# Position of the list-overflow count within the second layer's loop over node blocks

A Trainium2 kernel in Tile, reviewed for correctness before it was run.

## The reference

~~~python
import numpy as np
import jax
import jax.numpy as jnp
def _softmax(x, axis=-1):
    return jax.nn.softmax(x, axis=axis)
def _gelu(x):
    return jax.nn.gelu(x, approximate=True)
def _silu(x):
    return jax.nn.silu(x)
def _sigmoid(x):
    return jax.nn.sigmoid(x)
def _layernorm(x, axis=-1, eps=1e-5):
    m = jnp.mean(x, axis=axis, keepdims=True)
    v = jnp.var(x, axis=axis, keepdims=True)
    return (x - m) / jnp.sqrt(v + eps)
def _scatter_add(tgt, idx, src, axis=0):
    return tgt.at[idx].add(src)
def _segment_sum(src, seg, n):
    return jax.ops.segment_sum(src, seg, n)
kernel_name = 'mk_adj_resnorm_d2_adj_1024_1dfe27'
def setup_inputs(seed: int = 0):
    np.random.seed(seed)
    _w = jnp.asarray
    def _rec_inputs():
        import jax
        import jax.numpy as jnp
        _gk = jax.random.key(seed)
        x = 7.22e-05 + 1 * jax.random.normal(jax.random.fold_in(_gk, 1), (2708, 1024), jnp.float32)
        _a = jax.random.bernoulli(jax.random.fold_in(_gk, 2), 0.00295421, (2708, 2708))
        _a = jnp.logical_or(_a, jnp.swapaxes(_a, -1, -2))
        _a = jnp.logical_or(_a, jnp.eye(2708, dtype=bool))
        adj = _a.astype(jnp.int32)
        return x, adj
    x, adj = _rec_inputs()
    def _L0_gnn_setup():
        import jax, jax.numpy as jnp
        import numpy as np
        N, D, O = (8192, 1024, 1024)
        key = jax.random.key(seed)
        ks = jax.random.split(key, 6)
        s = 1.0 / np.sqrt(D)
        x = jax.random.normal(ks[0], (N, D), dtype=jnp.float32)
        adj = jax.random.randint(ks[1], (N, N), 0, 2, dtype=jnp.int32)
        Wf = jax.random.normal(ks[2], (D, D), dtype=jnp.float32) * s
        Wg = jax.random.normal(ks[3], (D, D), dtype=jnp.float32) * s
        W = jax.random.normal(ks[4], (D, O), dtype=jnp.float32) * s
        bf = jnp.zeros((D,), dtype=jnp.float32)
        bg = jnp.zeros((D,), dtype=jnp.float32)
        bW = jnp.zeros((O,), dtype=jnp.float32)
        return {'x': x, 'adj': adj, 'Wf': Wf, 'bf': bf, 'Wg': Wg, 'bg': bg, 'W': W, 'bW': bW}
    _L0_gnn_all = _L0_gnn_setup()
    _L0_gnn_in = {k: v for k, v in _L0_gnn_all.items() if k in ('Wf', 'bf', 'Wg', 'bg', 'W', 'bW', )}
    del _L0_gnn_all
    def _L1_gnn_setup():
        import jax, jax.numpy as jnp
        import numpy as np
        N = 8192
        F_IN = 1024
        F_OUT = 1024
        ALPHA = 0.2
        NEG_INF = -9000000000000000.0
        key = jax.random.key(seed)
        k0, k1, k2, k3, k4 = jax.random.split(key, 5)
        input = jax.random.normal(k0, (N, F_IN), dtype=jnp.float32)
        W = jax.random.normal(k1, (F_IN, F_OUT), dtype=jnp.float32) * np.sqrt(2.0 / (F_IN + F_OUT)).astype(np.float32)
        a1 = jax.random.normal(k2, (F_OUT, 1), dtype=jnp.float32) * 0.05
        a2 = jax.random.normal(k3, (F_OUT, 1), dtype=jnp.float32) * 0.05
        adj = jax.random.randint(k4, (N, N), 0, 2, dtype=jnp.int32)
        return {'input': input, 'adj': adj, 'W': W, 'a1': a1, 'a2': a2}
    _L1_gnn_all = _L1_gnn_setup()
    _L1_gnn_in = {k: v for k, v in _L1_gnn_all.items() if k in ('W', 'a1', 'a2', )}
    del _L1_gnn_all
    return {
        "x": x,
        "adj": adj,
        "L0_gnn_Wf": _L0_gnn_in["Wf"],
        "L0_gnn_bf": _L0_gnn_in["bf"],
        "L0_gnn_Wg": _L0_gnn_in["Wg"],
        "L0_gnn_bg": _L0_gnn_in["bg"],
        "L0_gnn_W": _L0_gnn_in["W"],
        "L0_gnn_bW": _L0_gnn_in["bW"],
        "L1_gnn_W": _L1_gnn_in["W"],
        "L1_gnn_a1": _L1_gnn_in["a1"],
        "L1_gnn_a2": _L1_gnn_in["a2"],
    }
def reference(x, adj, L0_gnn_Wf, L0_gnn_bf, L0_gnn_Wg, L0_gnn_bg, L0_gnn_W, L0_gnn_bW, L1_gnn_W, L1_gnn_a1, L1_gnn_a2):
    import jax
    import jax.numpy as jnp
    def _L0_gnn_ref(x, adj, Wf, bf, Wg, bg, W, bW):
        import jax, jax.numpy as jnp
        import numpy as np
        N, D, O = (8192, 1024, 1024)
        NEG = jnp.float32(-9000000000000000.0)
        f = x @ Wf + bf
        g = x @ Wg + bg
        e = jax.nn.relu(f @ g.T)
        scores = jnp.where(adj > 0, e, NEG)
        attention = jax.nn.softmax(scores, axis=1)
        x_W = x @ W + bW
        return attention @ x_W
    def _L1_gnn_ref(input, adj, W, a1, a2):
        import jax, jax.numpy as jnp
        import numpy as np
        N = 8192
        F_IN = 1024
        F_OUT = 1024
        ALPHA = 0.2
        NEG_INF = -9000000000000000.0
        h = input @ W
        f1 = h @ a1
        f2 = h @ a2
        e = jax.nn.leaky_relu(f1 + f2.T, negative_slope=ALPHA)
        neg = jnp.asarray(NEG_INF, dtype=e.dtype)
        scores = jnp.where(adj > 0, e, neg)
        attention = jax.nn.softmax(scores, axis=1)
        h_prime = attention @ h
        return jax.nn.relu(h_prime)
    x = _layernorm(x + _L0_gnn_ref(x, adj, L0_gnn_Wf, L0_gnn_bf, L0_gnn_Wg, L0_gnn_bg, L0_gnn_W, L0_gnn_bW), axis=-1)
    x = _layernorm(x + _L1_gnn_ref(x, adj, L1_gnn_W, L1_gnn_a1, L1_gnn_a2), axis=-1)
    return x
~~~

## The kernel before

This version deadlocked:

~~~text
DeadlockException: Deadlock detected!
Tile pt_11457 (needed by I-11458, InstMatmult from kernel.py::50) is waiting for a slot of tag 'pt' (without tag= or offset=, a tile's tag is its name) of pool 'ps_t' (bufs=2); all of that tag's slots are held by pt_11386, pt_11391.
If the tiles on a line above must be live at the same time, raise bufs= for their tag or give some of them another tag.
  line 1237, in kernel: with _tile.TileContext(nc) as tc:
~~~

Parts that the change does not touch are left out, as marked.

~~~python
from contextlib import ExitStack
import concourse.bass as bass
import concourse.tile as tile
from concourse import mybir
from concourse.masks import make_identity
from concourse._compat import with_exitstack
F32 = mybir.dt.float32
BF16 = mybir.dt.bfloat16
I32 = mybir.dt.int32
AF = mybir.ActivationFunctionType
ALU = mybir.AluOpType
AX = mybir.AxisListType
NEG = -9000000000000000.0
BIG = 3.4028234663852886e38
SLOPE = 0.2
EPS = 1e-5
def split_nodes(n):
    if n % 128 == 0:
        return [128] * (n // 128)
    nb = n // 128 + 1
    for k in range(nb):
        last = n - 128 * (nb - 1 - k) - 112 * k
# ... lines 23 to 25 left out
CAP = 40
NONE = 8192
SORTED = [10] + [7] * 4 + [6] * 13 + [5] * 30 + [4] * 28 + [3] * 9
BLOCKS = [
# ... lines 30 to 38 left out
GROUPS = [84]
# ... lines 40 to 42 left out
TILES = [SORTED[_g] for _g in GROUPS]
class InOrder:
    def __init__(self, tc, engine):
        self.tc, self.engine, self.last = tc, engine, None
    def __getattr__(self, name):
        op = getattr(self.engine, name)
        def run(*args, **kwargs):
            made = self.tc.keep_in_program_order(op(*args, **kwargs))
            if self.last is not None:
                self.tc.add_manual_dep(
# ... lines 53 to 80 left out
def listed_path(ctx, tc, x, adj, Wf, bf, Wg, bg, W, bW, W1, a1, a2, out):
    nc = tc.nc
    P = 128
    N, D = x.shape
    KC = D // P
    H = D // 512
    TW = D + 4
    NB = (N + P - 1) // P
    nsize = [min(P, N - P * b) for b in range(NB)]
    NG = (N + 31) // 32
# ... lines 91 to 94 left out
    QT = CAP // 4
    Q = 4
# ... lines 97 to 101 left out
    const = ctx.enter_context(tc.tile_pool(name="const", bufs=1))
    small = ctx.enter_context(tc.tile_pool(name="small", bufs=3))
    dram = ctx.enter_context(tc.tile_pool(name="dram", bufs=1, space=bass.MemoryType.DRAM))
    ps_t = ctx.enter_context(tc.tile_pool(name="ps_t", bufs=2, space=bass.MemoryType.PSUM))
    ps_m = ctx.enter_context(tc.tile_pool(name="ps_m", bufs=2, space=bass.MemoryType.PSUM))
    ps_s = ctx.enter_context(tc.tile_pool(name="ps_s", bufs=1, space=bass.MemoryType.PSUM))
    LD = dram.tile([N * Q, QT], I32, name="LD")
    T1 = dram.tile([N, TW], F32, name="T1")
    X1S = dram.tile([N, D], F32, name="X1S")
    ident = const.tile([P, P], F32, name="ident")
    make_identity(nc, ident)
    ones = const.tile([P, 1], F32, name="ones")
    nc.gpsimd.memset(ones, 1.0)
    ones3 = const.tile([35, P], BF16, name="ones3")
    nc.gpsimd.memset(ones3, 1.0)
    stack = const.tile([P, 32], F32, name="stack")
    rep = const.tile([P, Q, 32], F32, name="rep")
    quad = const.tile([P, Q], F32, name="quad")
# ... lines 120 to 127 left out
    SL = const.tile([P, NG, QT], I32, name="SL")
    SL0 = const.tile([P, NSL0, QT], I32, name="SL0")
    ids = const.tile([P, NB], I32, name="ids")
    nc.gpsimd.memset(ids[:, 0:1], 0)
    idq = const.tile([P, NG], I32, name="idq")
    flag = const.tile([1, 1], I32, name="flag")
    bad = const.tile([P, 4], F32, name="bad")
    f1 = const.tile([P, NB], F32, name="f1")
    nc.gpsimd.memset(f1, 0.0)
    s0 = const.tile([P, 1], F32, name="s0")
    rows3 = const.tile([35, D], BF16, name="rows3")
    c3, b3 = rows3[0:3], rows3[32:35]
    scores = [const.tile([P, Q, QT], F32, name=f"scores{i}") for i in range(2)]
# ... lines 141 to 146 left out
    wm = ctx.enter_context(tc.tile_pool(name="wm", bufs=1))
    M = wm.tile([P, KC, D], F32, name="M")
    rb = wm.tile([P, D], F32, name="rb")
    u1b = wm.tile([P, D], F32, name="u1b")
    u2b = wm.tile([P, D], F32, name="u2b")
    NSEG, SEG = 20, 136
    NCL = QT + 1
    with tc.tile_pool(name="pre", bufs=1) as pre:
        iota = pre.tile([P, N], F32, name="iota")
        nc.gpsimd.iota(iota, pattern=[[-1, N]], base=NONE, channel_multiplier=0,
                       allow_small_or_imprecise_dtypes=True)
        L = pre.tile([P, NB, CAP], F32, name="L")
        PL = pre.tile([P, NB, Q, QT], I32, name="PL")
        tot = pre.tile([P, NB], F32, name="tot")
        cnt = pre.tile([P, NB], F32, name="cnt")
        cls = pre.tile([P, NB], F32, name="cls")
# ... lines 163 to 165 left out
        none = pre.tile([P, 1], F32, name="none")
        nc.gpsimd.memset(none, float(NONE))
        def ramp(name, count, step, base, dtype=F32, part=0):
            t = pre.tile([P, count], dtype, name=name)
# ... lines 170 to 175 left out
        highs = pre.tile([P, NG], F32, name="highs")
        rows512 = ramp("rows512", NB, 512, 0)
        part4 = ramp("part4", 1, 0, 0, part=4)
        lower = pre.tile([P, P], BF16, name="lower")
# ... lines 180 to 182 left out
        early = pre.tile([P, NB, NB], F32, name="early")
# ... lines 184 to 186 left out
        onesb = pre.tile([P, P], BF16, name="onesb")
        nc.gpsimd.memset(onesb, 1.0)
        qcol = pre.tile([P, 1], F32, name="qcol")
# ... lines 190 to 204 left out
        with tc.tile_pool(name="adjp", bufs=3) as adjp, tc.tile_pool(name="cands", bufs=2) as cands, \
                tc.tile_pool(name="wt", bufs=1) as wt, tc.tile_pool(name="stage", bufs=3) as stage:
            def row_parts(rest, dst):
                for i in range(3):
                    t = pre.tile([1, 512], BF16, name="part", bufs=2)
                    nc.gpsimd.tensor_copy(t, rest)
                    nc.gpsimd.dma_start(dst[i:i + 1], t)
                    if i < 2:
                        nxt = pre.tile([1, 512], F32, name="rest", bufs=3)
                        nc.gpsimd.tensor_tensor(nxt, rest, t, op=ALU.subtract)
                        rest = nxt
            WfT = wt.tile([P, KC, D], F32, name="WfT")
            half_tile = lambda: wt.tile([P, KC, 512], F32, name="halfT", bufs=2)
# ... lines 218 to 222 left out
            def load_weights(upto):
                while len(loaded) < min(upto, len(order)):
                    w, k = order[len(loaded)]
                    t = stage.tile([P, D], F32, name="rows")
# ... lines 227 to 229 left out
            def turned(dst):
# ... lines 231 to 233 left out
                for k0 in range(0, KC, 4):
                    pt = ps_t.tile([P, 4, P], F32, name="pt")
# ... lines 236 to 238 left out
            def weights():
# ... lines 240 to 243 left out
                def m_product(k, h):
                    pm = ps_m.tile([P, H, 512], F32, name="pm")
# ... lines 246 to 249 left out
                def c_product(h):
                    half = slice(h * 512, (h + 1) * 512)
                    pm = ps_m.tile([P, H, 512], F32, name="pm")
# ... lines 253 to 257 left out
                    def take():
                        crow = pre.tile([1, 512], F32, name="rest", bufs=3)
# ... lines 260 to 265 left out
                def u_product(h, wT):
                    half = slice(h * 512, (h + 1) * 512)
                    pm = ps_m.tile([P, H, 512], F32, name="pm")
# ... lines 269 to 279 left out
                four = pre.tile([32, P], F32, name="four")
                for i, v in enumerate((bg, bf, a1, a2)):
                    act.dma_start(four[8 * i:8 * i + 8], v.rearrange("(k p) -> k p" if i < 2 else "(k p) o -> k (p o)", p=P))
                cols = pre.tile([P, 4, KC], F32, name="cols")
# ... lines 284 to 287 left out
                pt = ps_t.tile([P, 4, P], F32, name="pt")
# ... lines 289 to 292 left out
                for k in range(KC):
# ... lines 294 to 298 left out
                    if k in (2, 5):
                        half = slice(k // 3 * 512, k // 3 * 512 + 512)
                        brow = pre.tile([1, 512], F32, name="rest", bufs=3)
# ... lines 302 to 306 left out
                t = pre.tile([P, KC], F32, name="bfbg")
                t1 = pre.tile([P, 1], F32, name="bfbg1")
                nc.vector.scalar_tensor_tensor(t, bfc, 1.0, bgc, op0=ALU.mult, op1=ALU.mult, accum_out=t1)
                pt = ps_t.tile([P, 4, P], F32, name="pt")
# ... lines 311 to 334 left out
            def lists(b):
                n = nsize[b]
                t = adjp.tile([P, N], I32, name="adj")
# ... lines 338 to 342 left out
                cand = cands.tile([P, NSEG, 8], F32, name="cand")
# ... lines 344 to 351 left out
                j2 = cands.tile([P, CAP], F32, name="j2")
                nc.vector.tensor_scalar(j2[:n], L[:n, b, :], 0.0, 0.0, op0=ALU.is_gt, op1=ALU.add,
                                        accum_out=cnt[:n, b:b + 1])
                j3 = cands.tile([P, QT], F32, name="j3")
# ... lines 356 to 376 left out
        eq = pre.tile([P, NB, NCL], F32, name="eq")
        gt = pre.tile([P, NB, NCL], F32, name="gt")
        nc.vector.tensor_tensor(eq, bc(cls, 2, [P, NB, NCL]), bc(classes, 1, [P, NB, NCL]), op=ALU.is_equal)
        nc.vector.tensor_tensor(gt, bc(cls, 2, [P, NB, NCL]), bc(classes, 1, [P, NB, NCL]), op=ALU.is_gt)
        sumb = pre.tile([P, 2, NCL], BF16, name="sumb")
# ... lines 382 to 384 left out
        pt = ps_t.tile([P, 4, P], F32, name="pt")
        pe.matmul(pt[:, 0, :NCL], lower, sumb[:, 0, :], start=True, stop=False)
        pe.matmul(pt[:, 0, :NCL], onesb, sumb[:, 1, :], start=False, stop=True)
        same = pre.tile([P, NB, NB], F32, name="same")
        nc.vector.tensor_tensor(same, bc(cls, 2, [P, NB, NB]), bc(cls, 1, [P, NB, NB]), op=ALU.is_equal)
        nc.vector.tensor_mul(same, same, early)
        rank = pre.tile([P, 2, NB], F32, name="rank")
# ... lines 392 to 394 left out
        ranki = pre.tile([P, NB], I32, name="ranki")
        nc.vector.tensor_add(ranki, rank[:, 0, :], rank[:, 1, :])
        hl = pre.tile([P, 2, NB], I32, name="hl")
        nc.vector.tensor_scalar(hl[:, 0, :], ranki, 5, None, op0=ALU.logical_shift_right)
        nc.vector.tensor_scalar(hl[:, 1, :], ranki, 31, None, op0=ALU.bitwise_and)
        hlf = pre.tile([P, 2, NB], F32, name="hlf")
        nc.vector.tensor_copy(hlf, hl)
        low = pre.tile([P, NB, 32], F32, name="low")
        nc.vector.tensor_tensor(low, bc(hlf[:, 1, :], 2, [P, NB, 32]), bc(lows, 1, [P, NB, 32]), op=ALU.is_equal)
        low4 = pre.tile([P, NB, 2, 32], BF16, name="low4")
        act.activation(low4[:, :, 0, :], low, AF.Copy, scale=part4)
        nc.vector.tensor_tensor(low4[:, :, 1, :], low, bc(rows512, 2, [P, NB, 32]), op=ALU.mult)
        hot = pre.tile([P, NB, NG], BF16, name="hot")
# ... lines 408 to 411 left out
        pt = ps_t.tile([P, 4, P], F32, name="pt")
# ... lines 413 to 416 left out
        at64 = pre.tile([64, NG], F32, name="at64")
        nc.vector.tensor_copy(at64, pt[:64, 0, :NG])
        pt = ps_t.tile([P, 4, P], F32, name="pt")
# ... lines 420 to 426 left out
        t = pre.tile([P, NB], F32, name="badt")
        nc.vector.scalar_tensor_tensor(t, tot, 1.0, cnt, op0=ALU.mult, op1=ALU.not_equal, accum_out=bad[:, 1:2])
        t = pre.tile([P, NB], F32, name="badu")
        nc.vector.tensor_scalar(t, cnt, 0.0, 0.0, op0=ALU.is_equal, op1=ALU.add, accum_out=bad[:, 2:3])
        t = pre.tile([P, NB], F32, name="badv")
        nc.vector.tensor_scalar(t, L[:, :, 0], float(NONE), 0.0, op0=ALU.is_gt, op1=ALU.add,
                                accum_out=bad[:, 3:4])
    def turn(rows, n, dst, halves=False):
        pts = []
        for k0 in range(0, KC, 4):
            pt = ps_t.tile([P, 4, P], F32, name="pt")
# ... lines 438 to 448 left out
    def product(n, xT, w, row=None):
        pm = ps_m.tile([P, H, 512], F32, name="pm")
# ... lines 451 to 458 left out
    def split_product(xT, w, parts, row=None):
        pm = ps_m.tile([P, H, 512], F32, name="pm")
# ... lines 461 to 471 left out
        pm = ps_m.tile([P, H, 512], F32, name="pm")
# ... lines 473 to 486 left out
    def norm(z, n, made=None):
        st = small.tile([P, H, 6], F32, name="bst")
        mv = small.tile([P, 2], F32, name="mv")
# ... lines 490 to 494 left out
        var, r, t = (small.tile([P, 1], F32, name=s) for s in ("var", "rstd", "newton"))
# ... lines 496 to 503 left out
        sh = small.tile([P, 1], F32, name="sh")
# ... lines 505 to 507 left out
    MOST = max(sum(TILES[g] for g in gs) for gs in groups)
# ... lines 509 to 524 left out
    class Layer:
# ... lines 526 to 541 left out
        def soft(self, u):
            sc, shape = u.sc, [P, u.G, u.T]
            mq = small.tile([P, Q], F32, name="mq")
            dve.tensor_reduce(mq[:, :u.G], sc, AX.X, ALU.max)
            m4 = small.tile([32, Q, Q], F32, name="m4")
            for q in range(Q):
                dve.tensor_copy(m4[:, :u.G, q], mq[32 * q:32 * q + 32, :u.G])
            m1 = small.tile([32, Q], F32, name="m1")
# ... lines 550 to 554 left out
            u.st = self.stp.tile([P, MOST, 32], F32, name="st")
# ... lines 556 to 565 left out
            u.rs = small.tile([P, Q], F32, name="rs")
            dve.tensor_reduce(u.rs[:, :u.G], sc, AX.X, ALU.add)
        def sums(self, u, po, hooks, y):
            pt = ps_t.tile([P, 4, P], F32, name="pt")
# ... lines 570 to 574 left out
            ri = small.tile([P, H], F32, name="ri")
# ... lines 576 to 608 left out
    def masked(u):
        o = small.tile([P, Q, QT], F32, name="off")[:, :u.G, :u.T]
# ... lines 611 to 615 left out
    def spread(v, n, name):
        qd = small.tile([P, Q], F32, name=name)
        dve.tensor_scalar(qd[:n], quad[:n], v, None, op0=ALU.mult)
        return qd
    ring = ctx.enter_context(tc.tile_pool(name="ring", bufs=1)).tile([P, R0, TW], F32, name="ring")
    with ExitStack() as s0s:
        new_pool = lambda name, bufs: s0s.enter_context(tc.tile_pool(name=name, bufs=bufs))
        Wt = new_pool("w0", 1).tile([P, KC, D], F32, name="Wt")
        tp, frp = new_pool("tp", 2), new_pool("frp", Q)
        stp, xp, yp, jp = (new_pool(n, 1) for n in ("stp0", "xp", "yp", "jp0"))
        zs = new_pool("zp", 1).tile([P, TW], F32, name="z")
# ... lines 627 to 630 left out
        def load_x(b):
            xb[b] = xp.tile([P, D], F32, name="xb") if b > 0 else zs[:, :D]
            gather(pool, xb[b][:nrows[b]], x, ids[:nrows[b], b:b + 1])
        def dot(a, v, n, col):
            j = jp.tile([P, D], BF16, name="j")
            dve.scalar_tensor_tensor(j[:n], a, 1.0, v[:n], op0=ALU.mult, op1=ALU.mult, accum_out=col)
        def q_dot(b):
            n = nrows[b]
            qs = small.tile([P, 1], F32, name="qs")
            dot(xb[b][:n], rb, n, qs[:n])
            qd[b] = spread(qs[:n], n, "qd")
        def q_spread(b):
            n = nrows[b]
            pt = ps_t.tile([P, 4, P], F32, name="pt")
            pe.matmul(pt[:, 0, :Q], rep[:n], qd.pop(b)[:n], start=True, stop=True)
            yield
            q[b] = small.tile([P, Q], F32, name="q")
            dve.tensor_scalar(q[b], pt[:, 0, :Q], s0, None, op0=ALU.add)
        def x_turn(b):
            xTs[b] = tp.tile([P, KC, P], F32, name="xT")
# ... lines 651 to 654 left out
        def f_small():
            pm = whole(split_product(xTs.pop(0), M, yp.tile([P, D], F32, name="y"), 0))
            Fr[0, 0] = zs[:, :D]
            act.copy(Fr[0, 0], flat(pm))
        def replicate(b, k):
            Fr[b, k] = frp.tile([P, D], F32, name="Fr")
# ... lines 661 to 688 left out
            yield
            dot(z[:n, :D], u2b, n, z[:n, D:D + 1])
            dot(z[:n, :D], u1b, n, f1[:n, b:b + 1])
            yield
            if z is not zs:
                pool.memset(z[:, D + 1:], 0.0)
            scatter(T1[:, :], ids[:m, b:b + 1], z[:m])
        def first_gathers(g0, g1):
            dve.tensor_scalar(SL0[:, g0:g1], SL[:, g0:g1, :], float(N - 1), None, op0=ALU.min)
            lay.gathers()
        load_x(1)
        load_x(0)
        load_lists(1)
        load_lists(0)
        q_dot(1)
        q_dot(0)
        lay.most = len(units[0].tiles)
        first_gathers(1, 5)
        x_turn(1)
        spread0, spread1 = q_spread(0), q_spread(1)
        next(spread1)
        load_x(2)
        load_lists(2)
        lay.most += len(units[1].tiles)
        first_gathers(0, 1)
        x_turn(0)
        f_product(1)
        pool.memset(zs[:, D:], 0.0)
        load_lists(3)
        next(spread0)
        for steps in (spread1, spread0):
            for _ in steps:
                pass
        for k in range(Q):
            Fr[1, k] = frp.tile([P, D], F32, name="Fr")
        for h in range(H):
            c = slice(h * 512, (h + 1) * 512)
            for k in range(Q):
                take = dve.tensor_copy if h > 0 and k == 1 else act.copy
                for p in range(Q):
                    take(Fr[1, k][32 * p:32 * p + 32, c], F[1][32 * k:32 * k + 32, h, :])
        f_small()
        x_turn(2)
        f_product(2)
        act.dma_start(Wt, W.rearrange("(k p) d -> p k d", p=P))
        dots(units[0], 0, len(units[0].tiles))
        lay.most = len(lay.order)
        first_gathers(5, NSL0)
        soft(units[0])
        closing, loaded = iter(()), None
        for k, u in enumerate(units):
            nxt = units[k + 1] if k + 1 < len(units) else None
            b = u.b
            back = seq[k - 1] if k > 0 else None
            ahead = seq[k + 2] if k + 2 < NB else None
            first = k == 0
            po = ps_s.tile([P, H, 512], F32, name="po")
            y[b] = yp.tile([P, D], F32, name="y")
            if back is not None:
                for _ in yTs[back][1]:
                    pass
            reps = list(range(len(nxt.gs))) if nxt is not None and not first else []
            for r in reps[:1]:
                replicate(nxt.b, r)
            next(closing, None)
            if loaded is not None:
                q_dot(loaded)
                loaded = None
            next(closing, None)
            for r in reps[1:3]:
                replicate(nxt.b, r)
            if nxt is None:
                for _ in closing:
                    pass
                load_residual(back)
                Wp[back] = product(P, yTs.pop(back)[0], Wt, 32)
            lay.sums(u, po, {12: [lambda s=closing: [None for _ in s]]}, y[b])
            closing = iter(())
            if ahead is not None and not first:
                x_turn(ahead)
            if k + 3 < NB and not first:
                loaded = seq[k + 3]
                load_x(loaded)
            if back is not None and nxt is not None:
                load_residual(back)
                if back > 0:
                    Wp[back] = product(P, yTs.pop(back)[0], Wt, 32)
                else:
                    Wp[back] = whole(split_product(yTs.pop(back)[0], Wt, frp.tile([P, D], F32, name="Fr"), 32))
            spreading = iter(())
            if ahead is not None and not first:
                spreading = q_spread(ahead)
                next(spreading)
            for r in reps[3:]:
                replicate(nxt.b, r)
            if ahead is not None and not first:
                f_product(ahead)
            if ahead == NB - 1:
                sp.dma_start(M, W1.rearrange("(k p) d -> p k d", p=P))
            yT = tp.tile([P, KC, P], F32, name="xT")
            steps = turn(y[b], nrows[b], yT, halves=True)
            next(steps)
            yTs[b] = yT, steps
            if k + 4 < NB:
                load_lists(seq[k + 4])
            if nxt is not None:
                dots(nxt, 0, len(nxt.tiles))
            for _ in spreading:
                pass
            if nxt is not None:
                soft(nxt)
            if first:
                q_dot(ahead)
                for _ in q_spread(ahead):
                    pass
                loaded = seq[k + 3]
                load_x(loaded)
            if back is not None:
                closing = close(back)
                next(closing)
        b = NB - 1
        load_residual(b)
        for _ in yTs[b][1]:
            pass
        Wp[b] = product(nrows[b], yTs.pop(b)[0], Wt, 32)
        for _ in closing:
            pass
        for _ in close(b):
            pass
    with ExitStack() as s1s:
        new_pool = lambda name, bufs: s1s.enter_context(tc.tile_pool(name=name, bufs=bufs))
        tp, yp, zp, ovp = (new_pool(n, 1) for n in ("tp1", "yp1", "zp1", "ovp"))
        stp = new_pool("stp1", 2)
        x1 = [rb, u1b]
        z1 = [u2b, zp.tile([P, D], F32, name="z1")]
        more = new_pool("ring1", 1).tile([P, R1 - R0, TW], F32, name="more")
        units = cut(R1, Q, range(NB))
        lay = Layer(units, [ring, more], TW, T1[:, :], stp)
        prod, yTs, y = {}, {}, {}
        fq = ovp.tile([P, NB, Q], F32, name="fq")
        f1q = ovp.tile([P, NB, Q], F32, name="f1q")
        dve.tensor_tensor(fq, f1.unsqueeze(2).to_broadcast([P, NB, Q]), quad.unsqueeze(1).to_broadcast([P, NB, Q]),
                          op=ALU.mult)
        pt = ps_t.tile([P, 4, P], F32, name="pt")
        pe.matmul(pt[:, 0, :Q * NB], rep, fq.rearrange("p b q -> p (b q)"), start=True, stop=True)
        dve.tensor_copy(f1q.rearrange("p b q -> p (b q)"), pt[:, 0, :Q * NB])
        def scores1(u):
            for k, g in enumerate(u.gs):
                at = [lay.slots[(u.at + m) % lay.count] for m, tile in enumerate(u.tiles) if tile[0] == k]
                t0 = 0
                while t0 < len(at):
                    t, s = at[t0]
                    step = at[t0 + 1][1] - s if t0 + 1 < len(at) and at[t0 + 1][0] is t else 0
                    c = 1
                    while step > 0 and t0 + c < len(at) and at[t0 + c][0] is t and at[t0 + c][1] == s + c * step:
                        c += 1
                    dve.tensor_scalar(u.sc[:, k, t0:t0 + c], t[:, s:s + (c - 1) * step + 1:max(step, 1), D],
                                      f1q[:, u.b, k:k + 1], None, op0=ALU.add)
                    t0 += c
            dve.scalar_tensor_tensor(u.sc, u.sc, SLOPE, u.sc, op0=ALU.mult, op1=ALU.max)
            dve.tensor_add(u.sc, u.sc, masked(u))
            lay.soft(u)
        def close1(b):
            m, xt, z = valid[b], x1[b % 2], z1[b % 2]
            sp.dma_start(xt[:m], X1S[start[b]:start[b] + m, :])
            pm = prod.pop(b)
            def add(h):
                c = slice(h * 512, (h + 1) * 512)
                dve.scalar_tensor_tensor(z[:m, c], pm[:m, h, :], 0.0, xt[:m, c], op0=ALU.max, op1=ALU.add)
            if b + 1 < NB:
                dve.scalar_tensor_tensor(z[:m], flat(pm)[:m], 0.0, xt[:m], op0=ALU.max, op1=ALU.add)
            for _ in norm(z, m, None if b + 1 < NB else add):
                pass
            yield
            scatter(out, ids[:m, b:b + 1], z[:m])
        over = ovp.tile([P, NG, QT], F32, name="over")
        def mark_over(b):
            for g in groups[b]:
                if g == 0:
                    for q in range(Q):
                        pool.memset(over[32 * q:32 * q + valid[0], 0, TILES[0]:], 1.0)
                elif TILES[g] < QT:
                    pool.memset(over[:, g, TILES[g]:], 1.0)
        def count_over():
            dve.scalar_tensor_tensor(over, SL, float(N), over, op0=ALU.is_lt, op1=ALU.mult)
            dve.tensor_reduce(bad[:, 0:1], over, AX.XY, ALU.add)
            dve.tensor_reduce(bad[:, 0:1], bad, AX.X, ALU.add)
            pt = ps_t.tile([P, 4, P], F32, name="pt")
            pe.matmul(pt[0:1, 0, 0:1], bad[:, 0:1], ones, start=True, stop=True)
            act.copy(flag, pt[0:1, 0, 0:1])
        lay.gathers()
        pool.memset(over, 0.0)
        scores1(units[0])
        closing = iter(())
        waiting = []
        for k, u in enumerate(units):
            nxt = units[k + 1] if k + 1 < len(units) else None
            b = u.b
            back = b - 1 if b > 0 else None
            po = ps_s.tile([P, H, 512], F32, name="po")
            y[b] = yp.tile([P, D], F32, name="y1")
            if back is not None:
                for _ in yTs[back][1]:
                    pass
            lay.sums(u, po, {6: [lambda s=closing: [None for _ in s]]}, y[b])
            closing = iter(())
            if back is not None:
                if back > 0:
                    prod[back] = product(P, yTs.pop(back)[0], M)
                else:
                    prod[back] = whole(split_product(yTs.pop(back)[0], M, z1[1]))
            yT = tp.tile([P, KC, P], F32, name="yT")
            steps = turn(y.pop(b), nrows[b], yT, halves=True)
            next(steps)
            yTs[b] = yT, steps
            if waiting:
                closing = close1(waiting.pop())
                next(closing)
            if back is not None:
                waiting.append(back)
            if nxt is not None:
                scores1(nxt)
            for i in (2 * k, 2 * k + 1):
                if i < NB:
                    mark_over(i)
            if k == NB // 2 + 1:
                count_over()
            if k + 2 == NB:
                unfit = nc.values_load(flag[0:1, 0:1])
        for _ in closing:
            pass
        b = NB - 1
        for _ in yTs[b][1]:
            pass
        prod[b] = product(nrows[b], yTs.pop(b)[0], M)
        for b in waiting + [b]:
            for _ in close1(b):
                pass
    return unfit
@with_exitstack
def general_path(
    ctx: ExitStack,
    tc: tile.TileContext,
    x: bass.AP,
    adj: bass.AP,
    Wf: bass.AP,
    bf: bass.AP,
    Wg: bass.AP,
    bg: bass.AP,
    W: bass.AP,
    bW: bass.AP,
    W1: bass.AP,
    a1: bass.AP,
    a2: bass.AP,
    out: bass.AP,
):
    nc = tc.nc
    P = 128
    N, D = x.shape
    KC = D // P
    H = D // 512
    size = split_nodes(N)
    NB = len(size)
    off = [sum(size[:i]) for i in range(NB)]
    groups = []
    for i in range(NB):
        if groups and len(groups[-1]) < 4 and size[groups[-1][0]] >= size[i] and (
                size[groups[-1][0]] == size[i] or i == NB - 1):
            groups[-1].append(i)
        else:
            groups.append([i])
    NG = len(groups)
    gw = [sum(size[i] for i in g) for g in groups]
    goff = [off[g[0]] for g in groups]
    const = ctx.enter_context(tc.tile_pool(name="const", bufs=1))
    small = ctx.enter_context(tc.tile_pool(name="small", bufs=2))
    dram = ctx.enter_context(tc.tile_pool(name="dram", bufs=1, space=bass.MemoryType.DRAM))
    ps_m = ctx.enter_context(tc.tile_pool(name="ps_m", bufs=2, space=bass.MemoryType.PSUM))
    ps_t = ctx.enter_context(tc.tile_pool(name="ps_t", bufs=2, space=bass.MemoryType.PSUM))
    ps_o = ctx.enter_context(tc.tile_pool(name="ps_o", bufs=2, space=bass.MemoryType.PSUM))
    fts = dram.tile([NB * P, D], F32, name="fts")
    x1s = dram.tile([N, D], F32, name="x1s")
    V = const.tile([P, NB, D], F32, name="V")
    VT = V.rearrange("p b (k n) -> p b k n", k=KC)
    G = const.tile([P, KC * N], F32, name="G")
    gT = G.rearrange("p (k n) -> p k n", k=KC)
    ident = const.tile([P, P], F32, name="ident")
    make_identity(nc, ident)
    eps = const.tile([P, 1], F32, name="eps")
    nc.vector.memset(eps, EPS)
    bft = const.tile([P, KC], F32, name="bft")
    bgt = const.tile([P, KC], F32, name="bgt")
    f1 = const.tile([P, NB], F32, name="f1")
    f2 = const.tile([P, NB], F32, name="f2")
    turn = [0]
    def evac(dst, src):
        turn[0] += 1
        if turn[0] % 2:
            nc.vector.tensor_copy(dst, src)
        else:
            nc.scalar.copy(dst, src)
    def transpose_rows(rows, n, dst):
        for k0 in range(0, KC, 4):
            pt = ps_t.tile([P, 4, P], F32, name="pt")
            for k in range(4):
                nc.tensor.transpose(pt[:, k, :n], rows[:n, (k0 + k) * P:(k0 + k + 1) * P], ident[:n, :n])
            evac(dst[:, k0:k0 + 4, :n], pt[:, :, :n])
    with tc.tile_pool(name="wring", bufs=8) as wring, tc.tile_pool(name="bwp", bufs=1) as bwp:
        wf = G[:, 0:KC * D].rearrange("p (k d) -> p k d", k=KC)
        stage0 = KC * D
        xs0 = stage0 + 2 * 4 * D
        NXS = (KC * N - xs0) // D
        def load_x(i):
            xs = G[:, xs0 + (i % NXS) * D:xs0 + (i % NXS + 1) * D]
            nc.sync.dma_start(xs[:size[i]], x[off[i]:off[i] + size[i], :])
            return xs
        def x_group(g):
            rows = [load_x(i) for i in groups[g]]
            for i, r in zip(groups[g], rows):
                transpose_rows(r, size[i], VT[:, i])
        def f_group(g):
            ib, w = groups[g], size[groups[g][0]]
            nb = len(ib)
            st = G[:, stage0 + (g % 2) * 4 * D:stage0 + (g % 2 + 1) * 4 * D].rearrange(
                "p (b k n) -> p b k n", b=4, k=KC)
            for o in range(KC):
                pm = ps_m.tile([P, 512], F32, name="pm")
                for k in range(KC):
                    nc.tensor.matmul(pm[:, :nb * w], wf[:, k, o * P:(o + 1) * P],
                                     VT[:, ib[0]:ib[0] + nb, k, :w],
                                     start=(k == 0), stop=(k == KC - 1))
                nc.scalar.activation(st[:, :nb, o, :w], pm[:, :nb * w].rearrange("p (b n) -> p b n", b=nb),
                                     AF.Identity, bias=bft[:, o:o + 1])
            for b, i in enumerate(ib):
                nc.gpsimd.dma_start(
                    fts[i * P:(i + 1) * P, :].rearrange("p (k n) -> p k n", k=KC)[:, :, :size[i]],
                    st[:, b, :, :size[i]])
        ib = groups[-1]
        if size[ib[-1]] != size[ib[0]]:
            nc.vector.memset(VT[:, NB - 1, :, size[ib[-1]]:size[ib[0]]], 0.0)
        x_group(0)
        nc.scalar.dma_start(bft, bf.rearrange("(k p) -> p k", p=P))
        nc.scalar.dma_start(bgt, bg.rearrange("(k p) -> p k", p=P))
        bw2 = bwp.tile([H, 512], F32, name="bw2")
        nc.scalar.dma_start(bw2, bW.rearrange("(h d) -> h d", h=H))
        for k in range(KC):
            nc.scalar.dma_start(wf[:, k, :], Wf[k * P:(k + 1) * P, :])
        for g in range(NG):
            if g + 1 < NG:
                x_group(g + 1)
            f_group(g)
        wg = []
        for o in range(KC):
            t = wring.tile([P, KC, P], F32, tag="w", name="wg")
            nc.sync.dma_start(t, Wg[:, o * P:(o + 1) * P].rearrange("(k p) d -> p k d", p=P))
            wg.append(t)
        ww = []
        for o in range(KC):
            for g in range(NG):
                ib, w = groups[g], size[groups[g][0]]
                nb = len(ib)
                pm = ps_m.tile([P, 512], F32, name="pm")
                for k in range(KC):
                    nc.tensor.matmul(pm[:, :nb * w], wg[o][:, k, :], VT[:, ib[0]:ib[0] + nb, k, :w],
                                     start=(k == 0), stop=(k == KC - 1))
                nc.vector.tensor_scalar(gT[:, o, goff[g]:goff[g] + gw[g]], pm[:, :gw[g]],
                                        bgt[:, o:o + 1], None, op0=ALU.add)
            t = wring.tile([P, D], F32, tag="w", name="ww")
            nc.sync.dma_start(t, W[o * P:(o + 1) * P, :])
            ww.append(t)
        for i in range(NB):
            n = size[i]
            po = ps_o.tile([P, H, 512], F32, name="po")
            for h in range(H):
                nc.tensor.matmul(po[:n, h, :], ident[:H, h:h + 1].to_broadcast([H, n]), bw2,
                                 start=True, stop=False)
                for k in range(KC):
                    nc.tensor.matmul(po[:n, h, :], VT[:, i, k, :n], ww[k][:, h * 512:(h + 1) * 512],
                                     start=False, stop=(k == KC - 1))
            for h in range(H):
                evac(V[:n, i, h * 512:(h + 1) * 512], po[:n, h, :])
    att = ctx.enter_context(tc.tile_pool(name="att", bufs=2))
    S, NM, RS = {}, {}, {}
    def mask_chunk(i, g):
        n, s = size[i], S[i][:size[i], goff[g]:goff[g] + gw[g]]
        ad = ADJ[i, g][:n, :gw[g]]
        m = ad.bitcast(F32)
        nc.vector.tensor_scalar(m, ad, 0.0, BIG, op0=ALU.is_gt, op1=ALU.mult)
        nc.vector.scalar_tensor_tensor(s, m, NEG, s, op0=ALU.add, op1=ALU.min)
    ADJ = {}
    def load_adj(i, g):
        t = att.tile([P, 512], I32, name="adj")
        nc.sync.dma_start(t[:size[i], :gw[g]], adj[off[i]:off[i] + size[i], goff[g]:goff[g] + gw[g]])
        ADJ[i, g] = t
    def soft(i):
        n = size[i]
        NM[i] = small.tile([P, 1], F32, name="nm")
        RS[i] = small.tile([P, 1], F32, name="rs")
        nc.vector.tensor_reduce(NM[i][:n], S[i][:n], AX.X, ALU.max, negate=True)
        nc.scalar.activation(S[i][:n], S[i][:n], AF.Exp, bias=NM[i][:n], accum_out=RS[i][:n])
    def attend(i, hooks):
        n = size[i]
        po = ps_o.tile([P, H, 512], F32, name="po")
        def turn_group(q):
            pt = ps_t.tile([P, 4, P], F32, name="pt")
            for b, j in enumerate(groups[q]):
                nc.tensor.transpose(pt[:size[j], b, :n], S[i][:n, off[j]:off[j] + size[j]], ident[:n, :n])
            st = att.tile([P, 4, P], F32, name="sT")
            jn = [size[j] for j in groups[q]]
            if len(set(jn)) == 1:
                evac(st[:jn[0], :len(jn), :n], pt[:jn[0], :len(jn), :n])
            else:
                for b, m in enumerate(jn):
                    evac(st[:m, b, :n], pt[:m, b, :n])
            return st
        st = turn_group(0)
        for q in range(NG):
            nxt = turn_group(q + 1) if q + 1 < NG else None
            for b, j in enumerate(groups[q]):
                for h in range(H):
                    nc.tensor.matmul(po[:n, h, :], st[:size[j], b, :n], V[:size[j], j, h * 512:(h + 1) * 512],
                                     start=(j == 0), stop=(j == NB - 1))
            for f in hooks.get(q, []):
                f()
            st = nxt
        return po
    def finish(i, po, xt, zt, res, dst, relu):
        n = size[i]
        rows = slice(off[i], off[i] + n)
        nc.sync.dma_start(xt[:n], res[rows, :])
        ri = small.tile([P, 1], F32, name="ri")
        nc.vector.reciprocal(ri[:n], RS[i][:n])
        st = small.tile([P, H, 6], F32, name="bst")
        mv = small.tile([P, 2], F32, name="mv")
# ... lines 1123 to 1132 left out
        sd = small.tile([P, 1], F32, name="sd")
# ... lines 1134 to 1137 left out
    def scores0(i):
        n = size[i]
        fT = att.tile([P, KC, P], F32, name="fT", bufs=1)
        nc.sync.dma_start(fT[:, :, :n], fts[i * P:(i + 1) * P, :].rearrange("p (k n) -> p k n", k=KC)[:, :, :n])
        S[i] = att.tile([P, N], F32, name="S")
        for g in range(NG):
            load_adj(i, g)
            pm = ps_m.tile([P, 512], F32, name="pm")
# ... lines 1146 to 1181 left out
    for i in range(NB):
# ... lines 1183 to 1185 left out
        po = ps_o.tile([P, H, 512], F32, name="po")
# ... lines 1187 to 1195 left out
        pt = ps_t.tile([P, 4, P], F32, name="pt")
        nc.tensor.transpose(pt[:, 0, :n], f2[:n, i:i + 1].to_broadcast([n, P]), ident[:n, :n])
        evac(f2b[:, off[i]:off[i] + n], pt[:, 0, :n])
    def score1(i, g):
        n = size[i]
        if g == 0:
            S[i] = att.tile([P, N], F32, name="S")
# ... lines 1203 to 1218 left out
_INS = ['x', 'adj', 'L0_gnn_Wf', 'L0_gnn_bf', 'L0_gnn_Wg', 'L0_gnn_bg', 'L0_gnn_W', 'L0_gnn_bW',
        'L1_gnn_W', 'L1_gnn_a1', 'L1_gnn_a2']
_OUTS = [((2708, 1024), 'float32')]
def kernel(**inputs):
# ... lines 1223 to 1229 left out
    for name in _INS:
        a = _np.ascontiguousarray(inputs[name])
        arrays[f"in_{name}_dram"] = a
        args.append(nc.dram_tensor(f"in_{name}_dram", a.shape, _mybir.dt.from_np(a.dtype), kind="ExternalInput").ap())
    for i, (shape, dtype) in enumerate(_OUTS):
        dt = _mybir.dt.from_np(_np.dtype(dtype))
        args.append(nc.dram_tensor(f"out_{i}_dram", shape, dt, kind="ExternalOutput").ap())
# ... lines 1237 to 1242 left out
~~~

## The change

The listed path counts the neighbours that did not fit into the per-group tile counts and puts the total in `flag`, which later decides whether the general path must run. The previous build stopped because the count asked for a PSUM tile of tag `pt` while a block's turned output still held both slots. The count now runs in the same trip of the loop, after the previous block's turn has been finished and before the sums begin. It stays away from the kernel's tail, and `flag` is still ready well before `values_load`.

~~~diff
--- before.py
+++ after.py
@@ -889,8 +889,10 @@
             y[b] = yp.tile([P, D], F32, name="y1")
             if back is not None:
                 for _ in yTs[back][1]:
                     pass
+            if k == NB // 2 + 1:
+                count_over()
             lay.sums(u, po, {6: [lambda s=closing: [None for _ in s]]}, y[b])
             closing = iter(())
             if back is not None:
                 if back > 0:
@@ -910,10 +912,8 @@
                 scores1(nxt)
             for i in (2 * k, 2 * k + 1):
                 if i < NB:
                     mark_over(i)
-            if k == NB // 2 + 1:
-                count_over()
             if k + 2 == NB:
                 unfit = nc.values_load(flag[0:1, 0:1])
         for _ in closing:
             pass
~~~

## The check

The check is the build for the chip, then a run in the instruction-level simulator with its race detector on. The run must end, and the outputs must be finite and agree with the reference within bounds. The ways it can end:

A. it passes
B. a data race: two accesses to the same memory (SBUF, PSUM or DRAM) that nothing orders, a PSUM bank conflict among them
C. a semaphore race: a wait that different increments can meet, or an increment or clear that is not ordered with a wait and can change what the wait sees
D. deadlock or hang: instructions wait on each other for ever, whether the build finds the cycle, the simulator stops, or the run times out
E. NaN or inf turns up in an output or on the way
F. wrong values: finite, but they differ from the reference by more than the check allows
G. a read of memory that was never written or still holds another tile's data, or an access out of bounds
H. the build refuses the kernel: no space, an operand or instruction that the hardware rules do not allow, or a check of the builder such as low-precision accumulation
I. the chip stops the program with an error

## The review, before the run

**Slots of `pt` (the place with most risk).** `ps_t` has bufs=2, and KC = 1024 / 128 = 8, so one `turn` takes two `pt` tiles (`for k0 in range(0, KC, 4)`). That fills the tag. The deadlock message fits this: pt_11386 and pt_11391 are five numbers apart, which is a tile and four transposes.

With `halves=True`, `next(steps)` leaves the tiles unevacuated until the next trip's `for _ in yTs[back][1]: pass`. The old `count_over()` ran between those two points. Its matmul needed a third slot, while the evacuations that would free one came later in the code. ACT and DVE are chained in program order through `InOrder`, so nothing could move ahead.

At the new place in trip 12 the order is as follows:
- The drain of `yTs[11][1]` emits every evacuation of turn 11.
- `count_over` then allocates one `pt`, writes it with one matmul and reads it with `act.copy(flag, pt[0:1, 0, 0:1])`.
- `lay.sums` then takes its own `pt`.

At most two tiles are live, and each release depends only on earlier instructions. `lay.sums` already asks for a `pt` at this very point in other trips, so the pattern has been exercised.

**Other waits that could close a cycle.**
- The PE matmul waits for three DVE operations.
- Those queue behind `scores1(units[12])`, emitted earlier. The gathers they need do not wait on trip 12's PE work.
- `po` is a symbolic tile until its first write in `sums`, so it holds nothing during the count.
- `closing` at that moment has only its scatter left. `close1` runs `norm` to the end before its yield, so the count adds no pressure on `small`, and it uses no tile from that pool.
- `ps_m` holds at most `prod[k-1]` and `prod[k-2]`, which is two slots, unchanged.

**Later deadlocks that the first could have hidden.** Trips 13 to 21 repeat the earlier pattern. The tail drains the last turn and calls `product`, which uses `ps_m`. No other `pt` is requested between `next(steps)` and its drain: the `.tile(` lines shown for `soft`, `scores1`, `close1` and `norm` name none.

**Is the data complete?** N = 2708 gives NB = 22, so the count runs at k = 12. `mark_over` takes blocks 2k and 2k+1, so block 21 is marked at the end of k = 10. All marks precede the count in either position. `flag` is read at k = 20. `bad[:, 1:4]` is written in the preparation phase, and column 0 is written before the second reduce reads all four columns.

**Races.** `over` is written by Pool memsets and then read and rewritten by DVE. `SL` is only read here, as it is by the gathers. `pt` goes from PE to ACT, and `flag` from ACT to the register load. All are pool tiles, so Tile orders them. The in-place `over` uses the same pattern for input and output. The second `tensor_reduce` writes `bad[:, 0:1]` while its input includes that column, but this is one reduction whose single result per partition follows its reads.

**PSUM.** `pt` is 4 × 128 × 4 B = 2 KiB, one bank. The total is 2 + 2·2 + 2 = 8 banks, the whole of PSUM, unchanged. The matmul is a single `start=True, stop=True` group in its own bank, so under the Trainium skill's PSUM page it cannot clear another open group's written bits.

**Shapes, dtypes, numerics.** `over` and `SL` are both [128, 85, 10]. `AX.XY` reduces both free dimensions. The count stays far below 2^24, so fp32 is exact, and the copy into int32 is of a whole number. No layer arithmetic changes. The `SL` tile read is the one that the gathers and `first_gathers` already read.

**Least trust.** The left-out body of `turn` deserves the least trust: the fix needs the drain to evacuate both halves. The existing `sums` after the same drain supports that. Next is `values_load` inside the loop, which no run has yet reached.

Chances: A 0.87, B 0.02, C 0.01, D 0.05, E 0.01, F 0.02, G 0.01, H 0.01, I 0.00.

Forecast: A.

## The result

The version passed the check. It also gave the right result on a Trainium2 chip.

## Why

**The two slots of `pt`.** `ps_t` has `bufs=2`, and `turn` makes one `pt` for each pass of `for k0 in range(0, KC, 4)`. With KC = 8 that is two tiles, the whole tag.

In the earlier version the code order within one trip was as follows:
- `next(steps)` starts the turn.
- `close1`, `scores1` and `mark_over` follow, and then `count_over()` with its own `pt`.
- Only the next trip runs `for _ in yTs[back][1]: pass`, which finishes the turn.

The holders in the tool message, pt_11386 and pt_11391, carry lower numbers than the waiter pt_11457, so they were made first. The waiter is needed by I-11458, an `InstMatmult`, which fits the one `pe.matmul` in `count_over`. That matmul waits for a slot, and a slot comes free only once a turn tile has been read out, which comes later in the code.

The count also contains `act.copy(flag, pt[0:1, 0, 0:1])`, which waits for the matmul. Any read-out chained behind that copy on the same engine cannot start, which closes the circle.

In the changed version `count_over()` stands after the drain and before `lay.sums`. Every read of the two turn tiles is then earlier in the code than the third request. The count's own `pt` has one writer and one reader, and neither waits for a later request for a slot. Only the call's position changed, and the build went from a deadlock to a pass, so the pair of runs decides that the position was the cause.

**Completeness of the count.** NB = 22, so the call runs at k = 12. `for i in (2 * k, 2 * k + 1)` marks blocks 20 and 21 at the end of k = 10. Tile orders the Pool memsets of `over` before the DVE instruction that reads it, since both name the same tile.

**The read of `flag`.** `unfit = nc.values_load(flag[0:1, 0:1])` stands at k = 20, eight trips after `act.copy` writes `flag`.

**PSUM room.** `pt` takes one bank, and `pm` and `po` take two each. With bufs of 2, 2 and 1 that makes 2 + 4 + 2 = 8 banks. A third `pt` buffer would therefore not have fitted beside the others, and moving the call needs no room.

**Small slips that would break it (not run).**
- The call one statement higher, before the drain loop, would again ask for a third `pt` while the turn of the trip before holds two.
- The condition `k == NB // 2 - 1`, at the new place, would count at k = 10 before blocks 20 and 21 are marked. An overflow in those blocks would go unseen, with no error.
- A call after the `values_load` would let the load read a `flag` that nothing in the printed code had written.

**Not settled.** The body of `turn` is not fully printed, so which engine reads out each held tile, and thus the exact circle, is inferred. The message names no line of `count_over` or `turn`. The passing run also does not show the value of `flag`. Whether the count is right on an input that does overflow was not run.

## On a chip

A simulator pass leaves open what state the chip's PSUM is in at the start: the Trainium skill's page "PSUM — Partial Sum Buffer" says that, within one runtime process, data and written bits persist from the previous kernel on the core. The reported right result on a Trainium2 chip closes this for that run only.

## The review in hindsight

The forecast A was right. The deciding step was the slot count: a turn fills both `pt` slots, and the drain now comes before the count, so "At most two tiles are live, and each release depends only on earlier instructions." The review also compared the new place with `lay.sums`, which asks for a `pt` at the same point in other trips. It then looked past the first deadlock for a second one that the first could have hidden.

One statement was thinner than it sounds. "ACT and DVE are chained in program order through `InOrder`" explained why nothing could move ahead, but the review did not name the instruction that ties the read-outs to the stuck matmul. `act.copy(flag, pt[0:1, 0, 0:1])` in `count_over` is the natural candidate on ACT. This does not alter the verdict, since the new order needs no such link.

## What to carry to other kernels

When a generator such as `turn` stops at a yield with tiles still unread, treat every statement up to its drain as running with those slots taken. Count the live tiles of the tag at each new request in that span. A count above `bufs` is a place to trace, not yet a deadlock: in the first trip of the first layer `q_spread(ahead)` asks for a `pt` between `next(steps)` and the drain, its reader is on DVE, and the changed version builds. Check there whether the read-outs that would free a slot wait behind the new request. If there is no room for another buffer, moving the extra user to just after the drain can be enough, as the two builds here show. After such a move, check again that its inputs are complete at the new place and that its result is still written before it is read.
